# Hyperbolic self-attention tail: denominator factors as three-part BF16 products, table moved into `k2`, batch-0 averages rescheduled and logarithms grouped

A Trainium2 kernel in raw Bass, reviewed for correctness before it was run.

## The reference

~~~python
import numpy as np
import jax
import jax.numpy as jnp
def _softmax(x, axis=-1):
    return jax.nn.softmax(x, axis=axis)
def _gelu(x):
    return jax.nn.gelu(x, approximate=True)
def _silu(x):
    return jax.nn.silu(x)
def _sigmoid(x):
    return jax.nn.sigmoid(x)
def _layernorm(x, axis=-1, eps=1e-05):
    m = jnp.mean(x, axis=axis, keepdims=True)
    v = jnp.var(x, axis=axis, keepdims=True)
    return (x - m) / jnp.sqrt(v + eps)
def _scatter_add(tgt, idx, src, axis=0):
    return tgt.at[idx].add(src)
def _segment_sum(src, seg, n):
    return jax.ops.segment_sum(src, seg, n)
kernel_name = 'mk_perceiver_d1_seqx_r4_5b818a'
def setup_inputs(seed: int=0):
    np.random.seed(seed)
    _w = jnp.asarray
    def _rec_inputs():
        import jax
        import jax.numpy as jnp
        _rk = jax.random.key(seed)
        x = -0.0002928 + 1 * jax.random.normal(jax.random.fold_in(_rk, 1), (2, 256, 256), jnp.float32)
        _lenS = 256 - jax.random.randint(jax.random.fold_in(_rk, 7), (2,), 0, max(1, 256 // 4) + 1, jnp.int32)
        _lenS2 = 4096 - jax.random.randint(jax.random.fold_in(_rk, 8), (2,), 0, max(1, 4096 // 4) + 1, jnp.int32)
        _ctx_1024P = jax.random.normal(jax.random.fold_in(_rk, 11), (2, 16, 256), jnp.float32)
        _ctx_1024c = jax.random.dirichlet(jax.random.fold_in(_rk, 511), 0.3 * jnp.ones((16,), jnp.float32), (2, 4096))
        _ctx_1024t = jnp.einsum('bsk,bkd->bsd', _ctx_1024c, _ctx_1024P)
        _ctx_1024t = _ctx_1024t * jax.lax.rsqrt(jnp.mean(jnp.square(_ctx_1024t)) + 1e-12) * 0.953939
        ctx_1024 = 4.13588e-05 + 0.999923 * (_ctx_1024t + 0.3 * jax.random.normal(jax.random.fold_in(_rk, 611), (2, 4096, 256), jnp.float32))
        return (x, ctx_1024)
    x, ctx_1024 = _rec_inputs()
    def _L0_xattn_setup():
        import jax, jax.numpy as jnp
        import numpy as np
        HIDDEN = 256
        HEADS = 16
        HEAD_DIM = 64
        key = jax.random.key(seed)
        ks = jax.random.split(key, 7)
        B, Q, K = (2, 512, 1024)
        s = 1.0 / np.sqrt(HIDDEN)
        return {'query': jax.random.normal(ks[0], (B, Q, HIDDEN), dtype=jnp.float32), 'key': jax.random.normal(ks[1], (B, K, HIDDEN), dtype=jnp.float32), 'value': jax.random.normal(ks[2], (B, K, HIDDEN), dtype=jnp.float32), 'w_q': jax.random.normal(ks[3], (HIDDEN, HEADS * HEAD_DIM), dtype=jnp.float32) * s, 'w_k': jax.random.normal(ks[4], (HIDDEN, HEADS * HEAD_DIM), dtype=jnp.float32) * s, 'w_v': jax.random.normal(ks[5], (HIDDEN, HEADS * HEAD_DIM), dtype=jnp.float32) * s, 'w_o': jax.random.normal(ks[6], (HEADS * HEAD_DIM, HIDDEN), dtype=jnp.float32) * s}
    _L0_xattn_all = _L0_xattn_setup()
    _L0_xattn_in = {k: v for k, v in _L0_xattn_all.items() if k in ('w_q', 'w_k', 'w_v', 'w_o')}
    del _L0_xattn_all
    def _L0_attn_setup():
        import jax, jax.numpy as jnp
        import numpy as np
        D_MODEL = 256
        NUM_HEADS = 16
        HEAD_DIM = D_MODEL // NUM_HEADS
        CURVATURE = 1.0
        def _hyperbolic_distance(q, k, c):
            q_norm_sq = jnp.sum(q * q, axis=-1, keepdims=True)
            k_norm_sq = jnp.sum(k * k, axis=-1)[..., None, :]
            qk = jnp.einsum('bhnd,bhmd->bhnm', q, k)
            diff_sq = q_norm_sq + k_norm_sq - 2.0 * qk
            denom = (1.0 - c * q_norm_sq) * (1.0 - c * k_norm_sq)
            denom = jnp.maximum(denom, 1e-06)
            cosh_arg = 1.0 + 2.0 * c * diff_sq / denom
            cosh_arg = jnp.maximum(cosh_arg, 1.0)
            return jnp.arccosh(cosh_arg)
        key = jax.random.key(seed)
        kx, kq, kk, kv, ko = jax.random.split(key, 5)
        B, N = (2, 512)
        s = 1.0 / np.sqrt(D_MODEL)
        return {'x': jax.random.normal(kx, (B, N, D_MODEL), dtype=jnp.float32), 'wq': jax.random.normal(kq, (D_MODEL, D_MODEL), dtype=jnp.float32) * s, 'wk': jax.random.normal(kk, (D_MODEL, D_MODEL), dtype=jnp.float32) * s, 'wv': jax.random.normal(kv, (D_MODEL, D_MODEL), dtype=jnp.float32) * s, 'wo': jax.random.normal(ko, (D_MODEL, D_MODEL), dtype=jnp.float32) * s}
    _L0_attn_all = _L0_attn_setup()
    _L0_attn_in = {k: v for k, v in _L0_attn_all.items() if k in ('wq', 'wk', 'wv', 'wo')}
    del _L0_attn_all
    def _L0_ffn_setup():
        import jax, jax.numpy as jnp
        import numpy as np
        H = 256
        I = 256
        E = 8
        key = jax.random.key(seed)
        ks = jax.random.split(key, 8)
        s = 0.02
        x = jax.random.normal(ks[0], (4, 512, H), dtype=jnp.float32)
        Wg = jax.random.normal(ks[1], (H, E), dtype=jnp.float32) * s
        bg = jnp.zeros((E,), dtype=jnp.float32)
        W1 = jax.random.normal(ks[2], (E, H, I), dtype=jnp.float32) * s
        b1 = jnp.zeros((E, I), dtype=jnp.float32)
        W2 = jax.random.normal(ks[3], (E, I, H), dtype=jnp.float32) * s
        b2 = jnp.zeros((E, H), dtype=jnp.float32)
        return {'x': x, 'Wg': Wg, 'bg': bg, 'W1': W1, 'b1': b1, 'W2': W2, 'b2': b2}
    _L0_ffn_all = _L0_ffn_setup()
    _L0_ffn_in = {k: v for k, v in _L0_ffn_all.items() if k in ('Wg', 'bg', 'W1', 'b1', 'W2', 'b2')}
    del _L0_ffn_all
    return {'x': x, 'ctx_1024': ctx_1024, 'L0_xattn_w_q': _L0_xattn_in['w_q'], 'L0_xattn_w_k': _L0_xattn_in['w_k'], 'L0_xattn_w_v': _L0_xattn_in['w_v'], 'L0_xattn_w_o': _L0_xattn_in['w_o'], 'L0_attn_wq': _L0_attn_in['wq'], 'L0_attn_wk': _L0_attn_in['wk'], 'L0_attn_wv': _L0_attn_in['wv'], 'L0_attn_wo': _L0_attn_in['wo'], 'L0_ffn_Wg': _L0_ffn_in['Wg'], 'L0_ffn_bg': _L0_ffn_in['bg'], 'L0_ffn_W1': _L0_ffn_in['W1'], 'L0_ffn_b1': _L0_ffn_in['b1'], 'L0_ffn_W2': _L0_ffn_in['W2'], 'L0_ffn_b2': _L0_ffn_in['b2']}
def reference(x, ctx_1024, L0_xattn_w_q, L0_xattn_w_k, L0_xattn_w_v, L0_xattn_w_o, L0_attn_wq, L0_attn_wk, L0_attn_wv, L0_attn_wo, L0_ffn_Wg, L0_ffn_bg, L0_ffn_W1, L0_ffn_b1, L0_ffn_W2, L0_ffn_b2):
    import jax
    import jax.numpy as jnp
    def _L0_xattn_ref(query, key, value, w_q, w_k, w_v, w_o):
        import jax, jax.numpy as jnp
        import numpy as np
        HIDDEN = 256
        HEADS = 16
        HEAD_DIM = 64
        B, Q, _ = query.shape
        Kl = key.shape[1]
        scale = HEAD_DIM ** (-0.5)
        q = (query @ w_q).reshape(B, Q, HEADS, HEAD_DIM).transpose(0, 2, 1, 3)
        k = (key @ w_k).reshape(B, Kl, HEADS, HEAD_DIM).transpose(0, 2, 1, 3)
        v = (value @ w_v).reshape(B, Kl, HEADS, HEAD_DIM).transpose(0, 2, 1, 3)
        scores = jnp.einsum('bhqd,bhkd->bhqk', q, k) * scale
        attn = jax.nn.softmax(scores, axis=-1)
        out = jnp.einsum('bhqk,bhkd->bhqd', attn, v)
        out = out.transpose(0, 2, 1, 3).reshape(B, Q, HEADS * HEAD_DIM)
        return out @ w_o
    def _L0_attn_ref(x, wq, wk, wv, wo):
        import jax, jax.numpy as jnp
        import numpy as np
        D_MODEL = 256
        NUM_HEADS = 16
        HEAD_DIM = D_MODEL // NUM_HEADS
        CURVATURE = 1.0
        def _hyperbolic_distance(q, k, c):
            q_norm_sq = jnp.sum(q * q, axis=-1, keepdims=True)
            k_norm_sq = jnp.sum(k * k, axis=-1)[..., None, :]
            qk = jnp.einsum('bhnd,bhmd->bhnm', q, k)
            diff_sq = q_norm_sq + k_norm_sq - 2.0 * qk
            denom = (1.0 - c * q_norm_sq) * (1.0 - c * k_norm_sq)
            denom = jnp.maximum(denom, 1e-06)
            cosh_arg = 1.0 + 2.0 * c * diff_sq / denom
            cosh_arg = jnp.maximum(cosh_arg, 1.0)
            return jnp.arccosh(cosh_arg)
        B, N, D = x.shape
        H, Dh = (NUM_HEADS, HEAD_DIM)
        q = (x @ wq.T).reshape(B, N, H, Dh).transpose(0, 2, 1, 3)
        k = (x @ wk.T).reshape(B, N, H, Dh).transpose(0, 2, 1, 3)
        v = (x @ wv.T).reshape(B, N, H, Dh).transpose(0, 2, 1, 3)
        dist = _hyperbolic_distance(q, k, CURVATURE)
        attn = jax.nn.softmax(-dist, axis=-1)
        out = jnp.einsum('bhnm,bhmd->bhnd', attn, v)
        out = out.transpose(0, 2, 1, 3).reshape(B, N, D)
        return out @ wo.T
    def _L0_ffn_ref(x, Wg, bg, W1, b1, W2, b2):
        import jax, jax.numpy as jnp
        import numpy as np
        H = 256
        I = 256
        E = 8
        B, S, Hd = x.shape
        xf = x.reshape(-1, Hd)
        logits = xf @ Wg + bg
        gates = jax.nn.softmax(logits, axis=-1)
        idx = jnp.argmax(gates, axis=-1)
        h = jax.nn.gelu(jnp.einsum('th,ehi->tei', xf, W1) + b1, approximate=False)
        y = jnp.einsum('tei,eih->teh', h, W2) + b2
        out = jnp.take_along_axis(y, idx[:, None, None], axis=1)[:, 0, :]
        return out.reshape(B, S, Hd)
    x = x + _L0_xattn_ref(_layernorm(x, axis=-1), ctx_1024, ctx_1024, L0_xattn_w_q, L0_xattn_w_k, L0_xattn_w_v, L0_xattn_w_o)
    x = x + _L0_attn_ref(_layernorm(x, axis=-1), L0_attn_wq, L0_attn_wk, L0_attn_wv, L0_attn_wo)
    x = x + _L0_ffn_ref(_layernorm(x, axis=-1), L0_ffn_Wg, L0_ffn_bg, L0_ffn_W1, L0_ffn_b1, L0_ffn_W2, L0_ffn_b2)
    return x
_drawn_inputs = setup_inputs
def setup_inputs(seed=0):
    import zlib
    import numpy as np
    out = dict(_drawn_inputs(seed))
    spreads = {'L0_ffn_bg': (0.0, 0.1), 'L0_ffn_b1': (0.0, 0.709), 'L0_ffn_b2': (0.0, 0.1)}
    factors = {'L0_attn_wq': 7.882, 'L0_attn_wk': 6.671}
    for name, (base, spread) in spreads.items():
        noise = np.random.default_rng([zlib.crc32(name.encode()), seed]).standard_normal(out[name].shape)
        drawn = base * np.exp(spread * noise) if base else spread * noise
        out[name] = jnp.asarray(drawn.astype(out[name].dtype))
    for name, factor in factors.items():
        out[name] = (out[name] * factor).astype(out[name].dtype)
    return out
~~~

## The kernel before

This version passed the check below.

Parts that the change does not touch are left out, as marked.

~~~python
from contextlib import ExitStack
import concourse.bass as bass
from concourse import mybir
FP32 = mybir.dt.float32
FP16 = mybir.dt.float16
BF16 = mybir.dt.bfloat16
ALU = mybir.AluOpType
ACT = mybir.ActivationFunctionType
AX = mybir.AxisListType
P = 128
B, TQ, TK, D = 2, 256, 4096, 256
T = B * TQ
NT = T // P
NC = D // P
XH, XD = 16, 64
HP = XH // 2
STEPS = HP * B
SLOTS = TK // P
KCH = TK // 512
CS = 512 // P
WS = 16.0
XSCALE = XD ** -0.5 / WS
MS = 256.0
SH, SD = 16, 16
E, F = 8, 256
EPS = 1e-5
IQ = 7
DV = 7
TC = 10
LN = 9
SC = 0
ACC = 2
MX = 3
PK = 5
PV = 6
PM = 7
K_AT = {1: 0, 4: 1, 8: 2, 11: 3, 14: 4, 17: 5, 20: 6, 23: 7}
V_AT = {2: 1, 6: 2, 10: 3, 14: 4, 18: 5, 22: 6, 26: 7, 30: 0}
MAX_AT = {3: 0, 5: 1, 6: 2, 7: 3, 10: 4, 11: 5, 13: 6, 15: 7, 16: 8, 18: 9, 19: 10, 21: 11, 22: 12,
          24: 13, 25: 14, 27: 15}
Q_AT, SUM_AT, Y_AT, M_AT = 0, 5, 9, 30
TURN_AT = {20: 0, 23: 1, 27: 2, 29: 3}
TURN_BANK = (MX, MX + 1, PK, MX)
SPLIT_K_AT, SPLIT_V_AT = 16, 12
NU = 2 * KCH
NP = 8
NV = 4
def perceiver(nc, x, ctx, wq, wk, wv, wo, aq, ak, av, ao, gw, gb, w1, b1, w2, b2, out):
    stack = ExitStack()
    def sb(name, shape, dt=FP32):
        return stack.enter_context(nc.sbuf_tensor(name, shape, dt))
    def sem(name):
        return stack.enter_context(nc.semaphore(name))
    with stack:
        ps = stack.enter_context(nc.psum_tensor("ps", [P, 8, 512], FP32))
# ... lines 56 to 78 left out
        m_neg = sb("m_neg", [P, 2, P])
        ident = sb("ident", [P, P])
        sixteen = sb("sixteen", [P, XD])
        stats = sb("stats", [P, NT, 6])
        mv = sb("mv", [P, NT, 2])
        rstd = sb("rstd", [P, NT])
        var = sb("var", [P, NT])
        newton = sb("newton", [P, NT])
        stage = probs[:, :, :, :].rearrange("p (n a) h q -> p n (a h q)", n=2) \
            .rearrange("p n (t c) -> p n t c", c=D)
        hi32 = ctx_hi[:, :, :, :].rearrange("p b c k -> p (b c k)").bitcast(FP32)
        lo32 = ctx_lo[:, :, :, :].rearrange("p b c k -> p (b c k)").bitcast(FP32)
        w1_sb = hi32[:, 0:4096].rearrange("p (e c n) -> p e c n", e=E, c=NC)
        w2_sb = hi32[:, 4096:8192].rearrange("p (e c n) -> p e c n", e=E, c=NC)
        a_raw = lo32[:, 0:2048].rearrange("p (w t n) -> p w t n", w=4, t=NC)
        aqk_T = lo32[:, 2048:4096].rearrange("p (w c h d) -> p w c h d", w=2, c=NC, h=SH)
        avo_T = lo32[:, 4096:5120].rearrange("p (w c n) -> p w c n", w=2, c=NC)
        k1_32 = k1[:, :, :, :].rearrange("p b h k -> p (b h k)").bitcast(FP32)
        k2_32 = k2[:, :, :, :].rearrange("p b h k -> p (b h k)").bitcast(FP32)
        qx = k1_32[:, 0:2048].rearrange("p (g t) -> p g t", g=4)
        kx = k1_32[:, 2048:4096].rearrange("p (g t) -> p g t", g=4)
        rq = k1_32[:, 4096:6144].rearrange("p (g t) -> p g t", g=4)
        rk = k1_32[:, 6144:8192].rearrange("p (g t) -> p g t", g=4)
        square = lo32[:, 5120:6144].rearrange("p (n t) -> p n t", n=2)
        inv = lo32[:, 6144:6656]
        inv_t = lo32[:, 6656:7168]
        p32 = probs[:, :, :, :].rearrange("p n h q -> p (n h q)")
        ratio = lo32[:, 0:4096].rearrange("p (n k h q) -> p n k h q", n=2, k=2, h=4)
        root = p32[:, 0:4096].rearrange("p (n k h q) -> p n k h q", n=2, k=2, h=4)
        weight = k2_32[:, 0:8192].rearrange("p (g k h q) -> p g k h q", g=4, k=2, h=4)
        o_T = lo32[:, 5120:5632].rearrange("p (n q) -> p n q", n=2)
        hid = k2_32[:, 0:1024].rearrange("p (n t) -> p n t", n=2)
        hid_m = k2_32[:, 1024:2048].rearrange("p (n t) -> p n t", n=2)
        s32 = psums[:, :, :, :, :].rearrange("p b h k q -> p (b h k q)")
        vx = s32[:, 0:2048].rearrange("p (t h d) -> p t h d", t=NT, h=SH)
        orec = sb("orec", [P, B, 2, SH])
        sel = sb("sel", [P, 2, P])
        head_rows = sb("head_rows", [P, 4])
        gather = sb("gather", [P, 240])
        place = sb("place", [P, 4, P])
        vecs = sb("vecs", [P, 6])
        rvec = sb("rvec", [P, 10])
        ones1 = sb("ones1", [1, P])
        rank = sb("rank", [P, NT, E])
        gw_sb = sb("gw_sb", [P, NC, E])
        gb_sb = sb("gb_sb", [1, E])
        b1_T = sb("b1_T", [P, E * NC])
        lg = sb("lg", [P, NT, E])
        ge = sb("ge", [P, NT, E])
        best = sb("best", [P, NT, E])
        sel_b = sb("sel_b", [E, E, P], BF16)
        gs = sb("gs", [P, 4, NT])
        v32 = v_sb[:, :, :, :].rearrange("p n s d -> p (n s d)")
        best_T = v32[0:E, 0:T]
        best_b = v32[0:E, T:T + T // 2].bitcast(BF16)
# ... lines 134 to 157 left out
        s_mt = sem("s_mt")
        s_sc = sem("s_sc")
        s_pv = sem("s_pv")
        s_sum = sem("s_sum")
# ... lines 162 to 180 left out
        s_out = sem("s_out")
        s_tc = sem("s_tc")
        s_vec = sem("s_vec")
        s_vone = sem("s_vone")
# ... lines 185 to 193 left out
        s_iq = sem("s_iq")
        s_pl = sem("s_pl")
        s_pq = sem("s_pq")
        s_pk = sem("s_pk")
# ... lines 198 to 221 left out
        def slot_of(hp, b, s):
            return hp * (B * SLOTS) + (b * SLOTS + s)
        def step_of(hp, b):
            return hp * B + b
        def load_count(n, par, each):
            return (n - par) * (each // 2) + each
        def summed(n, s):
            if s < 0:
                return summed(n - 1, s + SLOTS)
            return n * (SLOTS // 2 - 1) + max(s // 2, 1)
        def first_step(hp, b):
            return isinstance(hp, int) and hp == 0 and b == 0
        def prepares(hp, b):
            return not (isinstance(hp, int) and hp == HP - 1 and b == B - 1)
        def attn_units():
            return [(((b * 4 + g) * 2 + kt) * 2 + jj, b * 4 + g, b, g, kt, jj) for b in range(B)
                    for g in range(4) for kt in range(2) for jj in range(2)]
        def tail_sp(sp):
            sp.dma_start(gw_sb[:, :, :], gw.rearrange("(c p) e -> p c e", p=P)).then_inc(s_small, 16)
            sp.dma_start(gb_sb[:, :], gb.rearrange("(a e) -> a e", a=1)).then_inc(s_small, 16)
            sp.wait_ge(s_v, (STEPS - 1) * KCH)
            for i, w in enumerate((aq, ak, av, ao)):
                sp.dma_start(a_raw[:, i, :, :], w.rearrange("(t p) n -> p t n", p=P)).then_inc(s_aw, 16)
            sp.dma_start(w1_sb.rearrange("p e c n -> p (e c) n"),
                         w1.rearrange("e (c p) n -> p (e c) n", p=P)).then_inc(s_ew, 16)
            sp.wait_ge(s_v, STEPS * KCH)
            sp.dma_start(w2_sb.rearrange("p e c n -> p (e c) n"),
                         w2.rearrange("e (c p) n -> p (e c) n", p=P)).then_inc(s_ew, 16)
            sp.wait_ge(s_sum, STEPS)
            sp.dma_start(b1_raw[:, :], b1.rearrange("e (i p) -> (e i) p", p=P)).then_inc(s_small, 16)
            sp.dma_start(b2_sb[:, :], b2).then_inc(s_small, 16)
            sp.wait_ge(s_x1, 2 * NT)
            sp.dma_start(out.rearrange("b (t p) c -> p (b t) c", p=P), x_sb[:, :, :]).then_inc(s_out, 16)
            sp.wait_ge(s_out, 16)
        def tail_constants(pool):
            for i, tile in enumerate((sel[:, :, :], sel_b[:, :, :], gather[:, :], place[:, :, :])):
                nc.gpsimd.memset(tile, 0.0).then_inc(s_tc, 1)
                pool.wait_ge(s_tc, i + 1)
            nc.gpsimd.memset(ones1[:, :], 1.0).then_inc(s_tc, 1)
            done = 5
            nc.gpsimd.memset(head_rows[:, :], 1.0).then_inc(s_tc, 1)
            for base, step, mult in ((0, -32, 1), (15, 32, -1)):
                done += 1
                pool.wait_ge(s_tc, done)
                nc.gpsimd.affine_select(out=head_rows[:, :], in_=head_rows[:, :],
                                        compare_op=ALU.is_ge, fill=0.0, base=base,
                                        pattern=[[step, 4]], channel_multiplier=mult) \
                    .then_inc(s_tc, 1)
            pool.wait_ge(s_tc, done + 1)
            for i, r in enumerate((16, 17)):
                nc.gpsimd.tensor_copy(sel[:, i, r:P:32], head_rows[:, :])
            nc.gpsimd.tensor_copy(gather[:, 112:128].rearrange("p (j r) -> p j r", r=4),
                                  head_rows[:, :].unsqueeze(2).to_broadcast([P, 4, 4]))
            for g in range(4):
                nc.gpsimd.tensor_tensor(
                    place[:, g, :].rearrange("p (j r) -> p j r", r=32)[:, :, 0:4],
                    ident[:, 16 * g:16 * g + 16].rearrange("p (j r) -> p j r", r=4),
                    ident[:, 64 + 16 * g:80 + 16 * g].rearrange("p (j r) -> p j r", r=4), ALU.add)
            nc.gpsimd.affine_select(out=sel_b[:, :, :], in_=sel_b[:, :, :], compare_op=ALU.not_equal,
                                    fill=1.0, base=0, pattern=[[-1, E], [0, P]],
                                    channel_multiplier=1).then_inc(s_tc, 1)
            pool.wait_ge(s_tc, done + 2)
            for e in range(E):
                i = nc.gpsimd.memset(rank[:, :, e], float(E - e))
            i.then_inc(s_tc, 1)
        def zero_rows(pool):
            pool.wait_ge(s_v, (STEPS - 1) * KCH)
            for w in range(2):
                for c in range(NC):
                    i = nc.gpsimd.memset(aqk_T[:, w, c, :, SD:32], 0.0)
            i.then_inc(s_vone, 1)
        def tail_pool(pool):
            pool.wait_ge(s_sum, STEPS)
            for t in range(NT):
                nc.gpsimd.memset(vx[:, t, :, SD:SD + 1], 1.0)
                i = nc.gpsimd.memset(vx[:, t, :, SD + 1:32], 0.0)
            i.then_inc(s_vone, 1)
            for gg in range(8):
                pool.wait_ge(s_r2, gg + 1)
                if gg >= 4:
                    pool.wait_ge(s_o, gg - 3)
                nc.gpsimd.tensor_tensor(
                    weight[:, gg % 4, :, :, :].rearrange("p k h q -> p (k h q)"),
                    root[:, gg % 2, :, :, :].rearrange("p k h q -> p (k h q)"),
                    ratio[:, gg % 2, :, :, :].rearrange("p k h q -> p (k h q)"),
                    ALU.add).then_inc(s_ra, 1)
        def turn_weights(pe, w):
            if w == 0:
                pe.wait_ge(s_aw, 4 * 16)
                pe.wait_ge(s_red, STEPS * NU)
            if w == 3:
                pe.wait_ge(s_ac, 1)
            for c in range(NC):
                for t in range(NC):
                    mm = pe.transpose(ps[:, TURN_BANK[w], (NC * c + t) * P:(NC * c + t + 1) * P],
                                      a_raw[:, w, t, c * P:(c + 1) * P], ident[:, :])
            mm.then_inc(s_at, 1)
        def take_turned(act, w):
# ... lines 320 to 327 left out
            else:
                if w == 2:
                    act.wait_ge(s_v, STEPS * KCH)
                nc.scalar.activation(avo_T[:, w - 2, :, :].rearrange("p c n -> p (c n)"),
                                     ps[:, TURN_BANK[w], :], ACT.Copy).then_inc(s_ac, 1)
        def tail_pe(pe):
            def transposes(src, bank):
                for c in range(NC):
                    for t in range(NT):
                        mm = pe.transpose(ps[:, bank + c, t * P:(t + 1) * P],
                                          src[:, t, c * P:(c + 1) * P], ident[:, :])
                    mm.then_inc(s_xt, 1)
            pe.wait_ge(s_ln, 2 * LN)
            pe.wait_ge(s_ac, 4)
            pe.wait_ge(s_or, STEPS)
            transposes(xn, 4)
            pe.wait_ge(s_xc, 2 * NC)
            for t in range(NT):
# ... lines 346 to 348 left out
                mm.then_inc(s_vp, 1)
            pe.wait_ge(s_tc, TC)
            def qk(i):
                w, g = divmod(i, 4)
# ... lines 353 to 359 left out
                mm.then_inc(s_qk, 1)
            def lengths(i):
                w, g = divmod(i, 4)
                pe.wait_ge(s_sq, i + 1)
                pe.matmul(ps[:, 4 + i % 2, :], sel[:, w, :], square[:, i % 2, :],
                          start=False, stop=True, skip_group_check=True).then_inc(s_nm, 1)
                mm = pe.matmul(ps[:, 6, :], gather[:, 112 - 16 * i:240 - 16 * i], square[:, i % 2, :],
                               start=(i == 0), stop=(i == 7))
                mm.then_inc(s_sl, 1)
            for i in range(9):
                if i < 8:
                    qk(i)
                if i >= 1:
                    lengths(i - 1)
            pe.wait_ge(s_iq, IQ)
            pe.wait_ge(s_qx, 8)
            for g in range(4):
                for w in range(2):
                    if g >= 1:
                        pe.wait_ge((s_pq, s_pk)[w], g)
                    rows = slice(64 * w, 64 * w + 64)
                    pe.matmul(ps[:, 4 + w, :], place[rows, g, :], inv[rows, :],
                              start=True, stop=True).then_inc(s_pl, 1)
            pe.wait_ge(s_vx, NT)
            def distances(m, b, g, kt, jj):
                if m == 0:
                    pe.wait_ge(s_pq, 4)
                    pe.wait_ge(s_pk, 4)
                if m >= 2:
                    pe.wait_ge(s_rt, 2 * (m - 1))
                keys = slice((2 * b + kt) * P, (2 * b + kt + 1) * P)
                for half, left, right in ((0, kx, qx), (1, rk, rq)):
                    for j in (2 * jj, 2 * jj + 1):
                        mm = pe.matmul(ps[:, j, half * TQ:(half + 1) * TQ],
                                       left[32 * j:32 * j + 32, g, keys],
                                       right[32 * j:32 * j + 32, g, b * TQ:(b + 1) * TQ],
                                       start=True, stop=True)
                mm.then_inc(s_dd, 1)
            def average(gg, b, g):
                pe.wait_ge(s_wt, gg + 1)
                if gg >= 2:
                    pe.wait_ge(s_oe, gg - 1)
                for kt in range(2):
                    for j in range(4):
                        mm = pe.matmul(ps[32 * j:32 * j + 32, 4 + gg % 2, 0:TQ],
                                       vx[:, 2 * b + kt, 4 * g + j, :], weight[:, g, kt, j, :],
                                       start=(kt == 0), stop=(kt == 1))
                mm.then_inc(s_o, 1)
            def turn_average(gg, b, g):
                pe.wait_ge(s_oe, gg + 1)
                if gg == 4:
                    pe.wait_ge(s_on2, 1)
                for t in range(2):
                    mm = pe.transpose(ps[:, 6 + t, g * P:(g + 1) * P], o_T[:, gg % 2, t * P:(t + 1) * P],
                                      ident[:, :])
                mm.then_inc(s_ot, 1)
            for m, gg, b, g, kt, jj in attn_units():
                distances(m, b, g, kt, jj)
                if b == 1 and kt == 1 and jj == 1:
                    average(g, 0, g)
                    if g >= 1:
                        turn_average(g - 1, 0, g - 1)
            turn_average(3, 0, 3)
            for g in range(4):
                average(4 + g, 1, g)
                if g >= 1:
                    turn_average(3 + g, 1, g - 1)
            turn_average(7, 1, 3)
            pe.wait_ge(s_on2, B)
            transposes(xn, 0)
            pe.wait_ge(s_xc, 3 * NC)
            for t in range(NT):
                for c in range(NC):
                    mm = pe.matmul(ps[:, t, 0:D], xnT[:, c, t * P:(t + 1) * P], avo_T[:, 1, c, :],
                                   start=(c == 0), stop=(c == NC - 1))
                mm.then_inc(s_y, 1)
            pe.wait_ge(s_small, 64)
            pe.transpose(ps[:, 7, 0:E * NC], b1_raw[:, :], ident[0:E * NC, 0:E * NC]).then_inc(s_bt, 1)
            pe.wait_ge(s_ln, 3 * LN)
            transposes(xn, 4)
            pe.wait_ge(s_xc, 4 * NC)
            for t in range(NT):
# ... lines 442 to 444 left out
                mm = pe.matmul(ps[:, 6, t * E:(t + 1) * E], ones1[:, :], gb_sb[:, :],
                               start=False, stop=True)
            mm.then_inc(s_gl, 1)
            pe.wait_ge(s_ew, 32)
            pe.wait_ge(s_x1, NT)
            pe.wait_ge(s_bc, 1)
            def hidden(i):
# ... lines 452 to 458 left out
                if it == 0:
                    if e >= 2:
                        pe.wait_ge(s_hm, NC * (e - 1))
                    pe.matmul(ps[:, 6 + e % 2, :], sel_b[:, e, :], best_b[:, :],
                              start=True, stop=True).then_inc(s_bt, 1)
            def outer(i):
                e, it = divmod(i, NC)
# ... lines 466 to 471 left out
            for t in range(NT):
                mm = pe.transpose(ps[0:E, 7, t * P:(t + 1) * P], best[:, t, :], ident[:, :])
            mm.then_inc(s_bt, 1)
            pe.wait_ge(s_bc, 3)
            for t in range(NT):
                pe.matmul(ps[:, t, 0:D], best_T[:, t * P:(t + 1) * P], b2_sb[:, :],
                          start=True, stop=False)
            for i in range(E * NC + 1):
                if i < E * NC:
                    hidden(i)
                if i >= 1:
                    outer(i - 1)
        def root_of_variance(act, part):
            act.wait_ge(s_ln, LN * part + 3)
            nc.scalar.activation(rstd[:, :], var[:, :], ACT.Sqrt).then_inc(s_sd, 1)
        def tail_act(act):
# ... lines 488 to 499 left out
            def squares(i):
# ... lines 501 to 503 left out
                nc.scalar.activation(square[:, i % 2, :], ps[:, 4 + i % 2, :], ACT.Square) \
                    .then_inc(s_sq, 1)
            def rows(i):
                w, g = divmod(i, 4)
                act.wait_ge(s_nm, i + 1)
# ... lines 509 to 514 left out
            for i in range(9):
                if i < 8:
                    squares(i)
                if i >= 1:
                    rows(i - 1)
            for g in range(4):
                act.wait_ge(s_pl, 2 * g + 1)
                nc.scalar.activation(rq[:, g, :], ps[:, 4, :], ACT.Copy).then_inc(s_pq, 1)
            def flat(v):
                return v.rearrange("p k h q -> p (k h q)")
            def roots(gg):
                act.wait_ge(s_rt, 8 * (gg + 1))
                if gg >= 2:
                    act.wait_ge(s_ra, gg - 1)
                nc.scalar.activation(flat(root[:, gg % 2, :, :, :]), flat(ratio[:, gg % 2, :, :, :]),
                                     ACT.Sqrt, scale=2.0)
                nc.scalar.activation(flat(ratio[:, gg % 2, :, :, :]), flat(ratio[:, gg % 2, :, :, :]),
                                     ACT.Sqrt, scale=2.0, bias=vecs[:, 5:6]).then_inc(s_r2, 1)
            def weights(gg, g):
                act.wait_ge(s_ra, gg + 1)
                nc.scalar.activation(flat(weight[:, g, :, :, :]), flat(weight[:, g, :, :, :]),
                                     ACT.Ln).then_inc(s_lg, 1)
                act.wait_ge(s_lg, gg + 1)
                nc.scalar.activation(flat(weight[:, g, :, :, :]), flat(weight[:, g, :, :, :]),
                                     ACT.Exp, scale=-2.0).then_inc(s_wt, 1)
            for b in range(B):
                for g in range(4):
                    roots(4 * b + g)
                for g in range(4):
                    weights(4 * b + g, g)
            take_xnT(2 * NC, 0)
            root_of_variance(act, 2)
            act.wait_ge(s_bt, 1)
            nc.scalar.activation(b1_T[:, :], ps[:, 7, 0:E * NC], ACT.Copy).then_inc(s_bc, 1)
            take_xnT(3 * NC, 4)
            act.wait_ge(s_g, 2)
            nc.scalar.activation(ge[:, :, :], lg[:, :, :], ACT.Exp).then_inc(s_ge, 1)
            act.wait_ge(s_bt, 2)
            nc.scalar.activation(best_T[:, :], ps[0:E, 7, :], ACT.Copy).then_inc(s_bc, 1)
            nc.scalar.activation(best_b[:, :], ps[0:E, 7, :], ACT.Copy).then_inc(s_bc, 1)
            act.wait_ge(s_bc, 1)
            for i in range(E * NC):
                act.wait_ge(s_h, i + 1)
                if i >= 2:
# ... lines 559 to 561 left out
        def row_vectors(dve):
            done = [0]
            def link(i):
                done[0] += 1
                i.then_inc(s_dv, 1)
                dve.wait_ge(s_dv, done[0])
            def ones_at(out, columns):
                return nc.vector.tensor_reduce(out, columns, AX.XY if len(columns.shape) > 2 else AX.X,
                                               ALU.add)
            for i, r in enumerate((16, 17)):
                ones_at(vecs[:, i:i + 1], ident[:, r:P:32])
            ones_at(vecs[:, 3:4], ident[:, :].rearrange("p (j d) -> p j d", d=32)[:, :, 0:SD])
            nc.vector.memset(vecs[:, 5:6], 2.0)
            for r in range(4):
                ones_at(rvec[:, r:r + 1], ident[:, r:P:4])
            ones_at(rvec[:, 4:5], ident[:, 0:64])
            link(ones_at(rvec[:, 5:6], ident[:, 64:P]))
            nc.vector.tensor_scalar(vecs[:, 4:5], vecs[:, 3:4], -3.0, 1.0, ALU.mult, ALU.add)
            r0, r1, r2, r3, rq_, rk_ = (rvec[:, i:i + 1] for i in range(6))
            sign, value, first, temp = (rvec[:, i:i + 1] for i in range(6, 10))
            nc.vector.tensor_tensor(first, r0, r1, ALU.add)
            link(nc.vector.tensor_tensor(temp, r2, r3, ALU.add))
            nc.vector.tensor_scalar(value, rk_, 1e6, rq_, ALU.mult, ALU.add).then_inc(s_vec, 1)
            dve.wait_ge(s_vec, 1)
            link(nc.vector.tensor_tensor(value, value, temp, ALU.mult))
            link(nc.vector.tensor_tensor(temp, r2, r3, ALU.subtract))
            link(nc.vector.tensor_tensor(sign, rk_, rq_, ALU.subtract))
            link(nc.vector.tensor_tensor(temp, temp, sign, ALU.mult))
            link(nc.vector.tensor_tensor(sign, r0, r1, ALU.subtract))
            nc.vector.tensor_tensor(sign, sign, temp, ALU.add).then_inc(s_vec, 1)
            assert done[0] == DV
        def tail_dve(dve, layernorm):
            def residual(part, count):
                for t in range(NT):
                    dve.wait_ge(s_y, count(t))
                    nc.vector.tensor_tensor(x_sb[:, t, :], x_sb[:, t, :], ps[:, t, 0:D], ALU.add) \
                        .then_inc(s_x1, 1)
                dve.wait_ge(s_x1, NT * (part + 1))
            layernorm(1)
            done = [0]
            def link(i):
                done[0] += 1
                i.then_inc(s_iq, 1)
                dve.wait_ge(s_iq, done[0])
            dve.wait_ge(s_sl, 8)
            link(nc.vector.tensor_scalar(inv, ps[:, 6, :], -1.0, 1.0, ALU.mult, ALU.add))
            link(nc.vector.tensor_scalar(inv_t, inv, 0.0, 1e-18, ALU.is_equal, ALU.mult))
            link(nc.vector.tensor_tensor(inv, inv, inv_t, ALU.add))
            link(nc.vector.reciprocal(inv, inv))
            link(nc.vector.tensor_scalar(inv, inv, rvec[:, 6:7], 0.0, ALU.mult, ALU.max))
            link(nc.vector.tensor_scalar(inv_t, inv, 0.0, rvec[:, 7:8], ALU.is_gt, ALU.mult))
            link(nc.vector.scalar_tensor_tensor(inv, inv, rvec[:, 8:9], inv_t, ALU.mult, ALU.add))
            for g in range(4):
                dve.wait_ge(s_pl, 2 * g + 2)
                nc.vector.tensor_copy(rk[:, g, :], ps[:, 5, :]).then_inc(s_pk, 1)
            def ratios(m, gg, kt, jj):
                dve.wait_ge(s_dd, m + 1)
                if kt == 0 and jj == 0 and gg >= 2:
                    dve.wait_ge(s_ra, gg - 1)
                heads = slice(2 * jj, 2 * jj + 2)
                part = ratio[:, gg % 2, kt, heads, :]
                nc.vector.tensor_scalar(part, ps[:, heads, 0:TQ], 0.0, None, ALU.max) \
                    .then_inc(s_rt, 1)
                dve.wait_ge(s_rt, 2 * m + 1)
                nc.vector.scalar_tensor_tensor(part, ps[:, heads, TQ:2 * TQ], 1e6, part,
                                               ALU.min, ALU.mult).then_inc(s_rt, 1)
            def take_average(gg):
                dve.wait_ge(s_o, gg + 1)
                if gg >= 2:
                    dve.wait_ge(s_ot, gg - 1)
                nc.vector.tensor_copy(o_T[:, gg % 2, :], ps[:, 4 + gg % 2, 0:TQ]).then_inc(s_oe, 1)
            def normalise(b):
                dve.wait_ge(s_ot, 4 * (b + 1))
                o = ps[:, 6:8, :].rearrange("p t (h d) -> p t h d", h=SH)
                for t in range(2):
                    i = nc.vector.reciprocal(orec[:, b, t, :], o[:, t, :, SD])
                i.then_inc(s_dv, 1)
                dve.wait_ge(s_dv, DV + b + 1)
                for t in range(2):
                    i = nc.vector.tensor_tensor(
                        xn[:, 2 * b + t, :].rearrange("p (h d) -> p h d", h=SH), o[:, t, :, 0:SD],
                        orec[:, b, t, :].unsqueeze(2).to_broadcast([P, SH, SD]), ALU.mult)
                i.then_inc(s_on2, 1)
            for m, gg, b, g, kt, jj in attn_units():
                ratios(m, gg, kt, jj)
                if b == 1 and kt == 0 and jj == 0 and g >= 1:
                    take_average(g - 1)
            take_average(3)
            normalise(0)
            for gg in range(4, 8):
                take_average(gg)
            normalise(1)
            residual(0, lambda t: t + 1)
            layernorm(2)
            def per_token(v):
                return v.unsqueeze(2).to_broadcast([P, NT, E])
            dve.wait_ge(s_gl, 1)
            logits = ps[:, 6, 0:NT * E].rearrange("p (t e) -> p t e", e=E)
            nc.vector.tensor_reduce(gs[:, 0, :], logits, AX.X, ALU.max).then_inc(s_g, 1)
            dve.wait_ge(s_g, 1)
            nc.vector.tensor_tensor(lg[:, :, :], logits, per_token(gs[:, 0, :]), ALU.subtract) \
                .then_inc(s_g, 1)
            dve.wait_ge(s_ge, 1)
            nc.vector.tensor_reduce(gs[:, 1, :], ge[:, :, :], AX.X, ALU.add).then_inc(s_g, 1)
            dve.wait_ge(s_g, 3)
            nc.vector.reciprocal(gs[:, 1, :], gs[:, 1, :]).then_inc(s_g, 1)
# ... lines 668 to 675 left out
            dve.wait_ge(s_g, 7)
            dve.wait_ge(s_tc, TC)
            nc.vector.tensor_tensor(best[:, :, :], best[:, :, :], rank[:, :, :], ALU.mult) \
                .then_inc(s_g, 1)
# ... lines 680 to 695 left out
        def _(sp):
            wqk_cols = [w.rearrange("(c p) n -> p c n", p=P) for w in (wq, wk)]
            wv_cols = wv.rearrange("(c p) n -> p c n", p=P)
            def load_wqk(par, hp):
                for i, w in enumerate(wqk_cols):
                    sp.dma_start(wqk_raw[:, par, i, :, :], w[:, :, bass.ds(hp * P, P)]) \
                        .then_inc(s_wqk[par], 16)
# ... lines 703 to 707 left out
            def copy_k2(n, par):
                for half in range(2):
                    sp.wait_ge(s_kh, n * (2 * KCH) + KCH * (half + 1))
                    keys = slice(half * (TK // 2), (half + 1) * (TK // 2))
                    for h in range(2):
                        rows = slice(64 * h, 64 * h + 64)
                        sp.dma_start(k2[rows, par, h, keys], k1[rows, par, h, keys]) \
                            .then_inc(s_k2[half], 16)
            sp.dma_start(x_sb[:, :, :], x.rearrange("b (t p) c -> p (b t) c", p=P)).then_inc(s_x, 16)
# ... lines 717 to 751 left out
        def _(pe):
# ... lines 753 to 823 left out
            def sums(n, par, q_step):
                if q_step is not None:
                    pe.wait_ge(s_ql, q_step + 1)
                pe.wait_ge(s_ps, summed(n, SLOTS - 1))
                for k in range(2):
                    for h in range(2):
# ... lines 830 to 839 left out
            def scores(g, s, n, par):
# ... lines 841 to 844 left out
                if s % (SLOTS // 2) == 0:
                    pe.wait_ge(s_k2[2 * s // SLOTS], (n + 1) * 32)
                keys = slice(s * P, (s + 1) * P)
                for h in range(2):
# ... lines 849 to 851 left out
                    mm = pe.matmul(ps[:, SC + s % 2, cols], k2[:, par, h, keys], q2[:, par, h, :],
                                   start=False, stop=True)
                mm.then_inc(s_sc, 1)
            def pv(g, s, n):
                pe.wait_ge(s_exp, g + 1)
# ... lines 857 to 917 left out
            pv(STEPS * SLOTS - 1, SLOTS - 1, STEPS - 1)
            pe.wait_ge(s_ya, STEPS - 1)
            sums(STEPS - 1, 1, None)
            project_o(STEPS - 1, 1)
            tail_pe(pe)
        @block.scalar
        def _(act):
# ... lines 925 to 965 left out
            def step(hp, b):
                n, more = step_of(hp, b), prepares(hp, b)
                for s in range(SLOTS):
                    g = slot_of(hp, b, s)
                    act.wait_ge(s_sc, g + 1)
                    at_least(act, s_pv, g - NP + 1)
                    if s % 2 == 0 and not (first_step(hp, b) and s < NP):
# ... lines 973 to 1018 left out
        def _(dve):
            def layernorm(part):
                done = [LN * part]
                def link(i):
                    done[0] += 1
                    i.then_inc(s_ln, 1)
                    dve.wait_ge(s_ln, done[0])
                for t in range(NT):
                    i = nc.vector.bn_stats(stats[:, t, :], x_sb[:, t, :])
# ... lines 1028 to 1031 left out
                link(nc.vector.tensor_scalar(var[:, :], mv[:, :, 1], EPS, None, ALU.add))
                dve.wait_ge(s_sd, part + 1)
                link(nc.vector.reciprocal(rstd[:, :], rstd[:, :]))
                link(nc.vector.tensor_tensor(newton[:, :], rstd[:, :], rstd[:, :], ALU.mult))
# ... lines 1036 to 1076 left out
            def take_max(n):
                dve.wait_ge(s_red, n * NU + NU)
                at_least(dve, s_mt, n)
                nc.vector.tensor_reduce(m_neg[:, :, 0:P:64], m_part[:, :, :, :].rearrange(
                    "p j t h -> p t h j"), AX.X, ALU.max, negate=True).then_inc(s_mn, 1)
            def context(n):
                for g in range(4 * n, 4 * n + 4):
# ... lines 1084 to 1101 left out
            def add_output(n, par):
                dve.wait_ge(s_yx, n + 1)
                at_least(dve, s_ya, n - 1)
                rows = x_sb[:, 2 * par:2 * par + 2, :].rearrange("p t c -> p (t c)")
                nc.vector.tensor_tensor(rows, rows, ps[:, PM, :], ALU.add).then_inc(s_ya, 1)
            def step(hp, b):
                n, more, first = step_of(hp, b), prepares(hp, b), first_step(hp, b)
# ... lines 1109 to 1158 left out
            add_output(STEPS - 1, 1)
            dve.wait_ge(s_ya, STEPS)
            tail_dve(dve, layernorm)
        @block.gpsimd
        def _(pool):
            nc.gpsimd.memset(ident[:, :], 0.0).then_inc(s_const, 1)
            nc.gpsimd.memset(sixteen[:, :], WS).then_inc(s_const, 1)
            pool.wait_ge(s_const, 2)
            nc.gpsimd.affine_select(out=ident[:, :], in_=ident[:, :], compare_op=ALU.not_equal,
                                    fill=1.0, base=0, pattern=[[-1, P]], channel_multiplier=1) \
                .then_inc(s_const, 1)
            for h in range(2):
                pool.wait_ge(s_const, 3 + h)
                nc.gpsimd.memset(k2[64 - 64 * h:P - 64 * h, :, h, :], MS).then_inc(s_const, 1)
            pool.wait_ge(s_const, 5)
            tail_constants(pool)
            def step(hp, b):
# ... lines 1176 to 1179 left out
                for s in range(3, SLOTS, 2):
                    if s == 5 and not prepares(hp, b):
                        zero_rows(pool)
                    pool.wait_ge(s_exp, slot_of(hp, b, s) + 1)
                    if s == 3:
                        at_least(pool, s_sum, n - 1)
                    else:
                        pool.wait_ge(s_ps, summed(n, s - 2))
                    nc.gpsimd.tensor_tensor(total, pairs[0] if s == 3 else total,
                                            pairs[s // 2 % (NP // 2)], ALU.add).then_inc(s_ps, 1)
            step(0, 0)
            step(0, 1)
# ... lines 1192 to 1197 left out
_INS = ["x", "ctx_1024", "L0_xattn_w_q", "L0_xattn_w_k", "L0_xattn_w_v", "L0_xattn_w_o", "L0_attn_wq",
        "L0_attn_wk", "L0_attn_wv", "L0_attn_wo", "L0_ffn_Wg", "L0_ffn_bg", "L0_ffn_W1", "L0_ffn_b1",
        "L0_ffn_W2", "L0_ffn_b2"]
def kernel(**inputs):
# ... lines 1202 to 1207 left out
    for name in _INS:
        a = _np.ascontiguousarray(inputs[name])
        arrays[f"in_{name}_dram"] = a
        args.append(nc.dram_tensor(f"in_{name}_dram", a.shape, _mybir.dt.from_np(a.dtype),
                                   kind="ExternalInput").ap())
    args.append(nc.dram_tensor("out_0_dram", (B, TQ, D), FP32, kind="ExternalOutput").ap())
# ... lines 1214 to 1217 left out
~~~

## The change

The change speeds up the distance part of the self-attention tail. The reciprocal denominator factors are split into three BF16 parts, and six part products are laid into the 32 rows of each head, so the second half of `distances` and the `place` matmuls run in BF16 at close to FP32 accuracy. The `place` table moves into dead `k2` space and is built by GpSimd once all scores are done. ScalarE groups its `Ln` calls apart from its `Exp` calls, and the batch-0 averages move later among the batch-1 distances so that TensorE does not wait for the weights too soon.

~~~diff
--- before.py
+++ after.py
@@ -23,11 +23,11 @@
 MS = 256.0
 SH, SD = 16, 16
 E, F = 8, 256
 EPS = 1e-5
-IQ = 7
+IQ = 12
 DV = 7
-TC = 10
+TC = 9
 LN = 9
 SC = 0
 ACC = 2
 MX = 3
@@ -96,27 +96,28 @@
         k1_32 = k1[:, :, :, :].rearrange("p b h k -> p (b h k)").bitcast(FP32)
         k2_32 = k2[:, :, :, :].rearrange("p b h k -> p (b h k)").bitcast(FP32)
         qx = k1_32[:, 0:2048].rearrange("p (g t) -> p g t", g=4)
         kx = k1_32[:, 2048:4096].rearrange("p (g t) -> p g t", g=4)
-        rq = k1_32[:, 4096:6144].rearrange("p (g t) -> p g t", g=4)
-        rk = k1_32[:, 6144:8192].rearrange("p (g t) -> p g t", g=4)
+        rq = k1_32[:, 4096:5120].bitcast(BF16).rearrange("p (g t) -> p g t", g=4)
+        rk = k1_32[:, 5120:6144].bitcast(BF16).rearrange("p (g t) -> p g t", g=4)
         square = lo32[:, 5120:6144].rearrange("p (n t) -> p n t", n=2)
         inv = lo32[:, 6144:6656]
         inv_t = lo32[:, 6656:7168]
+        inv_p = lo32[:, 7168:7936].bitcast(BF16).rearrange("p (i t) -> p i t", i=3)
         p32 = probs[:, :, :, :].rearrange("p n h q -> p (n h q)")
         ratio = lo32[:, 0:4096].rearrange("p (n k h q) -> p n k h q", n=2, k=2, h=4)
         root = p32[:, 0:4096].rearrange("p (n k h q) -> p n k h q", n=2, k=2, h=4)
         weight = k2_32[:, 0:8192].rearrange("p (g k h q) -> p g k h q", g=4, k=2, h=4)
         o_T = lo32[:, 5120:5632].rearrange("p (n q) -> p n q", n=2)
+        place = k2_32[:, 0:1536].bitcast(BF16).rearrange("p (w i g n) -> p w i g n", w=2, i=3, g=4)
         hid = k2_32[:, 0:1024].rearrange("p (n t) -> p n t", n=2)
         hid_m = k2_32[:, 1024:2048].rearrange("p (n t) -> p n t", n=2)
         s32 = psums[:, :, :, :, :].rearrange("p b h k q -> p (b h k q)")
         vx = s32[:, 0:2048].rearrange("p (t h d) -> p t h d", t=NT, h=SH)
         orec = sb("orec", [P, B, 2, SH])
         sel = sb("sel", [P, 2, P])
         head_rows = sb("head_rows", [P, 4])
         gather = sb("gather", [P, 240])
-        place = sb("place", [P, 4, P])
         vecs = sb("vecs", [P, 6])
         rvec = sb("rvec", [P, 10])
         ones1 = sb("ones1", [1, P])
         rank = sb("rank", [P, NT, E])
@@ -253,13 +254,13 @@
             sp.wait_ge(s_x1, 2 * NT)
             sp.dma_start(out.rearrange("b (t p) c -> p (b t) c", p=P), x_sb[:, :, :]).then_inc(s_out, 16)
             sp.wait_ge(s_out, 16)
         def tail_constants(pool):
-            for i, tile in enumerate((sel[:, :, :], sel_b[:, :, :], gather[:, :], place[:, :, :])):
+            for i, tile in enumerate((sel[:, :, :], sel_b[:, :, :], gather[:, :])):
                 nc.gpsimd.memset(tile, 0.0).then_inc(s_tc, 1)
                 pool.wait_ge(s_tc, i + 1)
             nc.gpsimd.memset(ones1[:, :], 1.0).then_inc(s_tc, 1)
-            done = 5
+            done = 4
             nc.gpsimd.memset(head_rows[:, :], 1.0).then_inc(s_tc, 1)
             for base, step, mult in ((0, -32, 1), (15, 32, -1)):
                 done += 1
                 pool.wait_ge(s_tc, done)
@@ -271,13 +272,8 @@
             for i, r in enumerate((16, 17)):
                 nc.gpsimd.tensor_copy(sel[:, i, r:P:32], head_rows[:, :])
             nc.gpsimd.tensor_copy(gather[:, 112:128].rearrange("p (j r) -> p j r", r=4),
                                   head_rows[:, :].unsqueeze(2).to_broadcast([P, 4, 4]))
-            for g in range(4):
-                nc.gpsimd.tensor_tensor(
-                    place[:, g, :].rearrange("p (j r) -> p j r", r=32)[:, :, 0:4],
-                    ident[:, 16 * g:16 * g + 16].rearrange("p (j r) -> p j r", r=4),
-                    ident[:, 64 + 16 * g:80 + 16 * g].rearrange("p (j r) -> p j r", r=4), ALU.add)
             nc.gpsimd.affine_select(out=sel_b[:, :, :], in_=sel_b[:, :, :], compare_op=ALU.not_equal,
                                     fill=1.0, base=0, pattern=[[-1, E], [0, P]],
                                     channel_multiplier=1).then_inc(s_tc, 1)
             pool.wait_ge(s_tc, done + 2)
@@ -290,8 +286,18 @@
                 for c in range(NC):
                     i = nc.gpsimd.memset(aqk_T[:, w, c, :, SD:32], 0.0)
             i.then_inc(s_vone, 1)
         def tail_pool(pool):
+            pool.wait_ge(s_sc, STEPS * SLOTS)
+            nc.gpsimd.memset(place, 0.0).then_inc(s_tc, 1)
+            pool.wait_ge(s_tc, TC + 1)
+            for product, parts in enumerate(((0, 0), (0, 1), (1, 0), (0, 2), (1, 1), (2, 0))):
+                for w, part in enumerate(parts):
+                    i = nc.gpsimd.tensor_copy(
+                        place[:, w, part, :, :].rearrange("p g (j n) -> p g j n", j=4)
+                        [:, :, :, 4 * product:4 * product + 4],
+                        ident[:, 64 * w:64 * w + 64].rearrange("p (g j r) -> p g j r", g=4, j=4))
+            i.then_inc(s_tc, 1)
             pool.wait_ge(s_sum, STEPS)
             for t in range(NT):
                 nc.gpsimd.memset(vx[:, t, :, SD:SD + 1], 1.0)
                 i = nc.gpsimd.memset(vx[:, t, :, SD + 1:32], 0.0)
@@ -371,16 +377,19 @@
                     qk(i)
                 if i >= 1:
                     lengths(i - 1)
             pe.wait_ge(s_iq, IQ)
+            pe.wait_ge(s_tc, TC + 2)
             pe.wait_ge(s_qx, 8)
             for g in range(4):
                 for w in range(2):
                     if g >= 1:
                         pe.wait_ge((s_pq, s_pk)[w], g)
                     rows = slice(64 * w, 64 * w + 64)
-                    pe.matmul(ps[:, 4 + w, :], place[rows, g, :], inv[rows, :],
-                              start=True, stop=True).then_inc(s_pl, 1)
+                    for i in range(3):
+                        mm = pe.matmul(ps[:, 4 + w, :], place[rows, w, i, g, :], inv_p[rows, i, :],
+                                       start=(i == 0), stop=(i == 2))
+                    mm.then_inc(s_pl, 1)
             pe.wait_ge(s_vx, NT)
             def distances(m, b, g, kt, jj):
                 if m == 0:
                     pe.wait_ge(s_pq, 4)
@@ -414,12 +423,13 @@
                                       ident[:, :])
                 mm.then_inc(s_ot, 1)
             for m, gg, b, g, kt, jj in attn_units():
                 distances(m, b, g, kt, jj)
-                if b == 1 and kt == 1 and jj == 1:
-                    average(g, 0, g)
-                    if g >= 1:
-                        turn_average(g - 1, 0, g - 1)
+                if b == 1 and g >= 2 and kt == 1:
+                    turned = 2 * (g - 2) + jj
+                    average(turned, 0, turned)
+                    if turned >= 1:
+                        turn_average(turned - 1, 0, turned - 1)
             turn_average(3, 0, 3)
             for g in range(4):
                 average(4 + g, 1, g)
                 if g >= 1:
@@ -529,18 +539,21 @@
                 nc.scalar.activation(flat(root[:, gg % 2, :, :, :]), flat(ratio[:, gg % 2, :, :, :]),
                                      ACT.Sqrt, scale=2.0)
                 nc.scalar.activation(flat(ratio[:, gg % 2, :, :, :]), flat(ratio[:, gg % 2, :, :, :]),
                                      ACT.Sqrt, scale=2.0, bias=vecs[:, 5:6]).then_inc(s_r2, 1)
-            def weights(gg, g):
+            def logarithms(gg, g):
                 act.wait_ge(s_ra, gg + 1)
                 nc.scalar.activation(flat(weight[:, g, :, :, :]), flat(weight[:, g, :, :, :]),
                                      ACT.Ln).then_inc(s_lg, 1)
+            def weights(gg, g):
                 act.wait_ge(s_lg, gg + 1)
                 nc.scalar.activation(flat(weight[:, g, :, :, :]), flat(weight[:, g, :, :, :]),
                                      ACT.Exp, scale=-2.0).then_inc(s_wt, 1)
             for b in range(B):
                 for g in range(4):
                     roots(4 * b + g)
+                for g in range(4):
+                    logarithms(4 * b + g, g)
                 for g in range(4):
                     weights(4 * b + g, g)
             take_xnT(2 * NC, 0)
             root_of_variance(act, 2)
@@ -610,8 +623,12 @@
             link(nc.vector.reciprocal(inv, inv))
             link(nc.vector.tensor_scalar(inv, inv, rvec[:, 6:7], 0.0, ALU.mult, ALU.max))
             link(nc.vector.tensor_scalar(inv_t, inv, 0.0, rvec[:, 7:8], ALU.is_gt, ALU.mult))
             link(nc.vector.scalar_tensor_tensor(inv, inv, rvec[:, 8:9], inv_t, ALU.mult, ALU.add))
+            for i in range(3):
+                link(nc.vector.tensor_copy(inv_p[:, i, :], inv))
+                if i < 2:
+                    link(nc.vector.tensor_tensor(inv, inv, inv_p[:, i, :], ALU.subtract))
             for g in range(4):
                 dve.wait_ge(s_pl, 2 * g + 2)
                 nc.vector.tensor_copy(rk[:, g, :], ps[:, 5, :]).then_inc(s_pk, 1)
             def ratios(m, gg, kt, jj):
@@ -643,10 +660,10 @@
                         orec[:, b, t, :].unsqueeze(2).to_broadcast([P, SH, SD]), ALU.mult)
                 i.then_inc(s_on2, 1)
             for m, gg, b, g, kt, jj in attn_units():
                 ratios(m, gg, kt, jj)
-                if b == 1 and kt == 0 and jj == 0 and g >= 1:
-                    take_average(g - 1)
+                if b == 1 and g >= 2 and kt == 1 and (g, jj) != (2, 0):
+                    take_average(2 * (g - 2) + jj - 1)
             take_average(3)
             normalise(0)
             for gg in range(4, 8):
                 take_average(gg)
~~~

## The check

The check is the build for the chip, then a run in the instruction-level simulator with its race detector on. The run must end, and the outputs must be finite and agree with the reference within bounds. The ways it can end:

A. it passes
B. a data race: two accesses to the same memory (SBUF, PSUM or DRAM) that nothing orders, a PSUM bank conflict among them
C. a semaphore race: a wait that different increments can meet, or an increment or clear that is not ordered with a wait and can change what the wait sees
D. deadlock or hang: instructions wait on each other for ever, whether the build finds the cycle, the simulator stops, or the run times out
E. NaN or inf turns up in an output or on the way
F. wrong values: finite, but they differ from the reference by more than the check allows
G. a read of memory that was never written or still holds another tile's data, or an access out of bounds
H. the build refuses the kernel: no space, an operand or instruction that the hardware rules do not allow, or a check of the builder such as low-precision accumulation
I. the chip stops the program with an error

## The review, before the run

**Schedule of the averages (least trust).** `weight` has four slots and `ratio` has two, so three engines and the PE are coupled here.

- DVE: `ratios` holds `if kt == 0 and jj == 0 and gg >= 2: dve.wait_ge(s_ra, gg - 1)`.
- Pool: the add for `gg >= 4` holds `pool.wait_ge(s_o, gg - 3)`, because it overwrites `weight[:, gg % 4]`.
- PE: `distances` holds `pe.wait_ge(s_rt, 2 * (m - 1))`. `s_o` rises only in `average`.

In the old code `average(0)` followed `distances(19)` (b=1, g=0, kt=1, jj=1). In the new code the condition is `b == 1 and g >= 2 and kt == 1`. The first hit is g=2, kt=1, jj=0, which is m = ((4+2)*2+1)*2 = 26.

Working through the units around it:
- `ratios(24)` has gg=6, kt=0, jj=0, so DVE waits for `s_ra >= 5`.
- `s_ra` = 5 is the Pool add with gg=4, which waits for `s_o >= 1`.
- `s_o` = 1 comes from `average(0)`, which the PE issues after `distances(26)`.
- `distances(26)` waits for `s_rt >= 50`. Each `ratios` call adds 2, so 50 means `ratios(24)` has finished.

This is a closed cycle: PE → DVE → Pool → PE. `distances(25)` still goes out, since its wait is 48 and `ratios(23)` gives 48. After that the values stay at `s_rt` = 48, `s_ra` = 4 and `s_o` = 0. ScalarE cannot break the cycle. It finishes `weights` 0 to 3 and `roots` 4 and 5, then waits for `s_rt >= 56` in `roots(6)`. All of `tail_pool` is visible and is the only source of `s_ra`. Each engine executes its own stream in order, so `average(0)` cannot overtake the blocked `distances(26)`.

The old placement was free of this. `average(0)` needed only `ratios(17)`, and `average(1)` came after `distances(23)`, before `ratios(28)` asked for `s_ra >= 6`.

**`place` in `k2_32[:, 0:1536]`.** The size is 2*3*4*128 BF16 = 1536 words. Pool waits for `s_sc >= STEPS * SLOTS`, and the PE had waited for the `s_k2` copies before those scores, so reads and DMA writes of `k2` are over. `weight[:, 0]` reuses these bytes, but only after `s_r2`, which follows `s_dd`, and the PE reaches that after `s_pq` and `s_pk` are 4. This is safe.

**`s_tc`.** Three memsets, `ones1`, `head_rows`, two selects, `sel_b` and `rank` make 9 = `TC`. The `place` memset makes 10, and the last copy makes 11. The PE waits for `TC + 2`. This is correct.

**`s_iq`.** Seven old links, three copies and two subtractions make 12 = `IQ`. `s_pl` still rises once per (g, w), eight in all.

**`inv_p`, `rq`, `rk`.** `inv_p` is 3*512 BF16 = 768 words at 7168:7936, clear of every visible `lo32` view. `rq` and `rk` each hold 2048 BF16 in 1024 words, inside the old range. Some aliases are hidden, which leaves a small doubt.

**Matmuls.** Both operands of each changed product are BF16. `place` accumulates three parts with `start=(i == 0)`, and each output row receives one nonzero part, so the copy to BF16 is exact. Rows 24 to 31 of each head are zero.

**Numerics.** Three BF16 parts carry about 24 bits. The dropped products are near 2^-24 relative or below. The 1e6 lanes split exactly.

**ScalarE.** `Ln` still waits for `s_ra` and `Exp` for `s_lg`; grouping them does not change the counts.

**Build.** The five-dimensional `memset(place, 0.0)` is contiguous. It carries a slight risk of refusal.

The Trainium skill's "Debugging Trainium Hangs" page lists an unsatisfiable set of semaphore waits as a cause of kernel hangs, and that is the case here.

Chances: A 2%, B 2%, C 1%, D 90%, E 0.5%, F 1%, G 1%, H 2%, I 0.5%.
Forecast: D.

## The result

The version deadlocked.

~~~text
DeadlockException: Deadlock detected!
simulate(): machine quiescent with 50 timeline(s) still parked — deadlock:
  core 0 I-198: parked on SemWait { wait: SyncWait { sync_type: semaphore, id: 157, ant_name: Some("s_x1"), wait_mode: sem_ge_imm, wait_value: Some(8), wait_reg: None }, receive_overhead_ns: 0 }
  core 0 I-4580: parked on DeviceAcquire { device: Engine { engine: PE, component: WAIT_STAGE }, role: OTHER, parts: DeviceParts { mask: 65535, mode: 0 } }
  core 0 I-4580: parked on SemWait { wait: SyncWait { sync_type: semaphore, id: 170, ant_name: Some("s_rt"), wait_mode: sem_ge_imm, wait_value: Some(50), wait_reg: None }, receive_overhead_ns: 29 }
  core 0 I-4581: parked on DeviceAcquire { device: Engine { engine: PE, component: WAIT_STAGE }, role: OTHER, parts: DeviceParts { mask: 65535, mode: 0 } }
  core 0 I-4582: parked on DeviceAcquire { device: Engine { engine: PE, component: WAIT_STAGE }, role: OTHER, parts: DeviceParts { mask: 65535, mode: 0 } }
  core 0 I-4583: parked on DeviceAcquire { device: Engine { engine: PE, component: WAIT_STAGE }, role: OTHER, parts: DeviceParts { mask: 65535, mode: 0 } }
  core 0 I-4585: parked on DeviceAcquire { device: Engine { engine: PE, component: WAIT_STAGE }, role: OTHER, parts: DeviceParts { mask: 65535, mode: 0 } }
  core 0 I-4586: parked on DeviceAcquire { device: Engine { engine: PE, component: WAIT_STAGE }, role: OTHER, parts: DeviceParts { mask: 65535, mode: 0 } }
  core 0 I-4587: parked on DeviceAcquire { device: Engine { engine: PE, component: WAIT_STAGE }, role: OTHER, parts: DeviceParts { mask: 65535, mode: 0 } }
  core 0 I-4588: parked on DeviceAcquire { device: Engine { engine: PE, component: WAIT_STAGE }, role: OTHER, parts: DeviceParts { mask: 65535, mode: 0 } }
  core 0 I-4590: parked on DeviceAcquire { device: Engine { engine: PE, component: ISSUE_QUEUE }, role: OTHER, parts: DeviceParts { mask: 65535, mode: 0 } }
  core 0 I-6351: parked on SemWait { wait: SyncWait { sync_type: semaphore, id: 170, ant_name: Some("s_rt"), wait_mode: sem_ge_imm, wait_value: Some(56), wait_reg: None }, receive_overhead_ns: 4 }
  core 0 I-7334: parked on SemWait { wait: SyncWait { sync_type: semaphore, id: 172, ant_name: Some("s_ra"), wait_mode: sem_ge_imm, wait_value: Some(5), wait_reg: None }, receive_overhead_ns: 7 }
  core 0 I-7336: parked on DeviceAcquire { device: Engine { engine: DVE, component: WAIT_STAGE }, role: OTHER, parts: DeviceParts { mask: 65535, mode: 0 } }
[cut]
~~~

## The repair

A later version passed the same check. Against the failing version:

~~~diff
--- before.py
+++ after.py
@@ -418,24 +418,24 @@
                 pe.wait_ge(s_oe, gg + 1)
                 if gg == 4:
                     pe.wait_ge(s_on2, 1)
                 for t in range(2):
                     mm = pe.transpose(ps[:, 6 + t, g * P:(g + 1) * P], o_T[:, gg % 2, t * P:(t + 1) * P],
                                       ident[:, :])
                 mm.then_inc(s_ot, 1)
             for m, gg, b, g, kt, jj in attn_units():
                 distances(m, b, g, kt, jj)
-                if b == 1 and g >= 2 and kt == 1:
-                    turned = 2 * (g - 2) + jj
-                    average(turned, 0, turned)
-                    if turned >= 1:
-                        turn_average(turned - 1, 0, turned - 1)
-            turn_average(3, 0, 3)
+                if (b, g, kt, jj) == (1, 1, 1, 1):
+                    for done in range(4):
+                        average(done, 0, done)
+                        if done >= 1:
+                            turn_average(done - 1, 0, done - 1)
+                    turn_average(3, 0, 3)
             for g in range(4):
                 average(4 + g, 1, g)
                 if g >= 1:
                     turn_average(3 + g, 1, g - 1)
             turn_average(7, 1, 3)
             pe.wait_ge(s_on2, B)
             transposes(xn, 0)
             pe.wait_ge(s_xc, 3 * NC)
             for t in range(NT):
@@ -655,22 +655,22 @@
                 i.then_inc(s_dv, 1)
                 dve.wait_ge(s_dv, DV + b + 1)
                 for t in range(2):
                     i = nc.vector.tensor_tensor(
                         xn[:, 2 * b + t, :].rearrange("p (h d) -> p h d", h=SH), o[:, t, :, 0:SD],
                         orec[:, b, t, :].unsqueeze(2).to_broadcast([P, SH, SD]), ALU.mult)
                 i.then_inc(s_on2, 1)
             for m, gg, b, g, kt, jj in attn_units():
                 ratios(m, gg, kt, jj)
-                if b == 1 and g >= 2 and kt == 1 and (g, jj) != (2, 0):
-                    take_average(2 * (g - 2) + jj - 1)
-            take_average(3)
-            normalise(0)
+                if (b, g, kt, jj) == (1, 1, 1, 1):
+                    for done in range(4):
+                        take_average(done)
+                    normalise(0)
             for gg in range(4, 8):
                 take_average(gg)
             normalise(1)
             residual(0, lambda t: t + 1)
             layernorm(2)
             def per_token(v):
                 return v.unsqueeze(2).to_broadcast([P, NT, E])
             dve.wait_ge(s_gl, 1)
             logits = ps[:, 6, 0:NT * E].rearrange("p (t e) -> p t e", e=E)
~~~

## Which parts matter

Each of these was run through the same check:

- only the part of the repair at lines 427 to 432 (from `if b == 1 and g >= 2 and kt == 1:`) of the failing version: deadlocked, as before
- only the part of the repair at lines 664 to 667 (from `if b == 1 and g >= 2 and kt == 1 and (g, jj) != (2, 0):`) of the failing version: deadlocked, as before

## Why

**The fault.** The diff moves the first batch-0 average on TensorE from after `distances(19)` to after `distances(26)`. The lines are `if b == 1 and g >= 2 and kt == 1:` and `average(turned, 0, turned)`. Units are numbered m = ((b*4+g)*2+kt)*2+jj, so the first hit (b=1, g=2, kt=1, jj=0) is m = 26.

**Code order on each engine:**
- TensorE: `distances(25)`, `distances(26)`, then `average(0)`, the first call to raise `s_o`.
- VectorE: `ratios(23)`, then `ratios(24)`, the first unit with gg = 6. After its `s_dd` wait it stops at `dve.wait_ge(s_ra, gg - 1)`, that is 5.
- GpSimd: the adds for gg = 0 to 3, then the add for gg = 4. That add waits on `pool.wait_ge(s_o, gg - 3)`, that is 1, and raises `s_ra` to 5.

**The cycle.**
- `distances(26)` waits on `pe.wait_ge(s_rt, 2 * (m - 1))`, that is 50. Each `ratios` call adds 2, so 50 needs `ratios(24)` to finish.
- `ratios(24)` waits for the fifth add.
- That add waits for `average(0)`.
- `average(0)` stands behind `distances(26)` in TensorE's own stream.

**The message.**
- `s_rt` wait value 50 is `distances(26)`. VectorE waits on odd values of `s_rt`, and ScalarE on multiples of 8.
- `s_ra` wait value 5 is `ratios(24)`. ScalarE also has waits for 5 on `s_ra`, but it is held before them, at `s_rt` 56 in `roots(6)` (8 * 7).
- `s_x1` wait value 8 is SP's `sp.wait_ge(s_x1, 2 * NT)` before the output DMA; VectorE's wait for 8 on it comes later than the instruction that holds VectorE.
- GpSimd's wait on `s_o` is not in the printed part, because the list is cut. It follows from the code.

**The repair.** Both hunks are needed, and together they cure the fault rather than silence the check. All four batch-0 averages and their turns now follow `distances(23)`. All four batch-0 `take_average` calls and `normalise(0)` follow `ratios(23)`. `distances(23)` needs only `s_rt` 44, which is `ratios(21)`. The averages and takes then hand over through `s_o`, `s_oe` and `s_ot` in matching order. `s_o` reaches 4 before `ratios(24)` asks for the fifth add.

Each half alone deadlocked. Their messages are not shown; the code gives these cycles:
- **TensorE half only.** `average(0)` and `average(1)` run after `distances(23)`. Then `turn_average(0)` waits for `s_oe` 1, and `distances(24)` stands behind it. VectorE has `ratios(24)` ahead of `take_average(0)`, which now follows `ratios(27)`. `ratios(24)` waits for `s_dd` 25, from `distances(24)`.
- **VectorE half only.** `take_average(0)` stands before `ratios(24)` and waits for `s_o` 1. On TensorE `distances(26)` stands before `average(0)` and waits for `s_rt` 50, from `ratios(24)`.

By the same counts, issuing `average(0)` alone after `distances(25)`, with the rest unchanged, would also break the original cycle (not run).

**Not involved.** The BF16 split, the moved `place`, the new `s_tc` and `s_iq` counts and the separated `Ln` loop are untouched by the repair, and the later version passes with them.

**Not settled.** Whether the one-unit shift is enough, and at which instruction each partial repair parked.

## On a chip

Yes, the kernel would hang on a chip: the cycle is made of semaphore waits in the kernel's own in-order engine streams. The Trainium skill's "Debugging Trainium Hangs" page names an unsatisfiable set of semaphore waits as a cause of kernel hangs, and its "TensorE: Matmul & The Clock Gate" page lets only weight loads move ahead while matmuls stay in program order. No chip run is shown.

## The review in hindsight

The review was right in both letter and cause. The step that decided it was turning the new condition into a unit number (`The first hit is g=2, kt=1, jj=0`, m = 26). It then put numbers to the three waits that meet there: `s_rt` 50, `s_ra` 5 and `s_o` 1.

Both visible values, 50 and 5, appear in the tool's list. So does 56, which the review predicted for ScalarE in `roots(6)`. The review also checked the old placement against the same waits, which showed that the move itself was at fault.

Its remaining small doubts, the hidden aliases around `inv_p`, `rq` and `rk` and the five-dimensional `memset(place, 0.0)`, are closed, as far as this check goes, by the later version. That version keeps both and passes. No real flaw is visible.

## What to carry to other kernels

When a consumer is moved later in one engine's stream, find which slot-reuse wait its semaphore feeds, and number the first producer trip that needs the slot back. Here `weight` has four slots, so the fifth add needs the first average, and that average must not stand behind an instruction that depends on the fifth add. When one side of a handshake between two engines moves, recheck the order on the other side too: here each half of the repair alone still deadlocked.
